# A change to a kernel

A Trainium2 kernel in raw Bass. Each change is traced through the code before it is run; then its result is given, and at the end why.

## The kernel

This version passes the check below. Parts that the changes do not touch are left out, as marked.

~~~python
from contextlib import ExitStack
import concourse.bass as bass
import numpy as np
from concourse import mybir
F32 = mybir.dt.float32
F32R = mybir.dt.float32r
I32 = mybir.dt.int32
ALU = mybir.AluOpType
ACT = mybir.ActivationFunctionType
AX_X = mybir.AxisListType.X
P = 128
TOK = 256
TT = TOK // P
D = 1024
KC = D // P
CTX = 4096
CHUNK = 512
NCHUNK = CTX // CHUNK
GROUP = 2048
# ... lines 20 to 25 left out
EXPERTS, INTER = 16, 256
# ... lines 27 to 29 left out
NIBBLES = 8
QT0, KT0 = H0 * HD0 // P, KV0 * HD0 // P
G_Q0, G_WO0, G_QKV, G_WOA, G_Q1, G_WO1 = QT0 // 2, 2 * QT0 // 4, 3 * KC // 4, 2 * KC // 4, H1 // 2, 2 * H1 // 4
# ... lines 33 to 35 left out
        self.name, self.per, self.groups, self.start, self.base, self.latent = name, per, groups, start, base, latent
# ... lines 37 to 50 left out
class Attention:
    def __init__(self, name, heads, kv, hd, keys):
        self.name, self.H, self.KV, self.hd, self.S = name, heads, kv, hd, keys
        self.per = heads // kv
        self.chunks = [min(CHUNK, keys - c) for c in range(0, keys, CHUNK)]
# ... lines 56 to 67 stand in the diff
    A0 = Attention("a0", H0, KV0, HD0, S0)
    A1 = Attention("a1", H1, KV1, HD1, S1)
    P0 = Projection("p0", KT0 + 4, 3, 0, 0, KT0 + TT)
    PK = Projection("pk", KV1, 4, P0.end, P0.base + 3 + 2 * NCHUNK, 0)
    PV = Projection("pv", 8, 4, PK.end, PK.base + 4 + 2 * NCHUNK, 0)
    def dram(name, shape):
        return nc.dram_tensor(name, shape, F32, kind="Internal").ap()
# ... lines 75 to 87 left out
    with root:
        def sb(stack, name, shape, dt=F32):
            return stack.enter_context(nc.sbuf_tensor(name, shape, dt))
        sems = {}
        def sem(name):
            if name not in sems:
                sems[name] = root.enter_context(nc.semaphore(name))
            return sems[name]
        x_res = sb(root, "x_res", [P, TT, D])
        ident = sb(root, "ident", [P, P])
        zero = sb(root, "zero", [P, 512])
        stats = sb(root, "stats", [P, TT, 2, 6])
        mv = sb(root, "mean_var", [P, TT, 2])
        nrm = sb(root, "norm_steps", [P, 4, TT])
        with ExitStack() as s_x:
            xTh = sb(s_x, "xT_high", [P, KC, TOK], F32R)
            xTl = sb(s_x, "xT_low", [P, KC, TOK], F32R)
            stage = sb(s_x, "stage", [P, 2, GROUP])
# ... lines 106 to 139 left out
            with ExitStack() as s:
# ... lines 141 to 149 left out
                    qkv = sb(r, "qkv", [P, TT, 1536])
# ... lines 151 to 163 left out
                with ExitStack() as r:
                    packed = sb(r, "packed", [P, D], I32)
                    scale_b = sb(r, "scales", [P, D])
                    bias_b = sb(r, "bias", [P, D])
# ... lines 168 to 176 left out
                with ExitStack() as r:
# ... lines 178 to 183 left out
                    toep_l = sb(r, "toeplitz_low", [P, D], F32R)
# ... lines 185 to 190 stand in the diff
                    comb = sb(r, "combine", [P, TT, EXPERTS])
                    combT = sb(r, "combineT", [EXPERTS, TOK])
# ... lines 193 to 224 left out
        pb = root.enter_context(nc.psum_tensor("banks", [P, 8, 512], F32))
# ... lines 226 to 231 left out
        BASE, n = {}, PV.base + 4 + 2 * NCHUNK
# ... lines 233 to 235 left out
        USED, n = {}, 0
# ... lines 237 to 242 left out
        def load_group(sp, at, i, dst, src):
            if not (isinstance(i, int) and at + 2 * i < 2):
                sp.wait_ge(sem("group_low"), at + 2 * i - 1)
            sp.dma_start(dst, src).then_inc(half(at % 2), 16)
        def high_group(act, at, i, dst, src):
            act.wait_ge(half(at % 2), 16 * (at // 2 + i + 1))
            act.activation(dst, src, ACT.Copy).then_inc(sem("group_high"), 1)
        def low_group(dve, at, i, dst, src, high):
# ... lines 251 to 257 stand in the diff
            weights_used(act, name, i, s)
            at, i = (BASE[name] + s, i) if at is None else (at, 0)
            high_group(act, at, i, wh[:, s], stage[:, at % 2])
        def low_weights(dve, name, i, s, at=None):
            at, i = (BASE[name] + s, i) if at is None else (at, 0)
            low_group(dve, at, i, wl[:, s], stage[:, at % 2], wh[:, s])
# ... lines 264 to 273 left out
        def stage_half(at):
            return stage[:, at % 2]
# ... lines 276 to 304 left out
        def item_before(p, i, r, part=None):
            if part == "latent":
                n, per = p.first(NCHUNK - 2) + p.per + r, p.per
# ... lines 308 to 315 left out
            return p.first(i) - p.per + last_in(p.per, r)
        def last_in(per, slot):
# ... lines 318 to 325 stand in the diff
                if p is PK:
                    if isinstance(i, int) and i == 0:
                        sp.wait_ge(sem("xT_banks"), 4)
                    if not isinstance(i, int) or i >= 2:
                        sp.wait_ge(sem("prj_out"), PK.first(i - 1))
                    sp.dma_start(rope_t[:, s], t["rope_k"][i]).then_inc(sem(f"table_loaded{s}"), 16)
# ... lines 332 to 334 left out
            def other_chunks(p):
                chunk(p, 1, 1)
                with sp.Fori(1, NCHUNK // 2) as j:
                    for s in range(2):
                        chunk(p, 2 * j + s, s)
            def stream(name, pairs, start=0):
# ... lines 341 to 350 stand in the diff
                        if kind == "q":
# ... lines 352 to 369 left out
            def output_weights(name, a, tiles_d):
                order, w = output_order(a)
                for n, (kind, g) in enumerate(order):
# ... lines 373 to 376 left out
                    else:
                        load_group(sp, at, 0, stage[:, at % 2], t["w_" + name][g])
# ... lines 379 to 384 stand in the diff
                sp.dma_start(dst[:], t[name]).then_inc(sem("s4_loaded"), 16)
            sp.dma_start(s_step[:, 0:1], t["log_step"].partition_broadcast(P)).then_inc(sem("s4_loaded"), 16)
            for n in range(2):
# ... lines 388 to 392 left out
                if n == 0:
                    sp.wait_ge(sem("zeroed"), 1)
                    sp.dma_start(kern_d[0:P].unsqueeze(0), zero[0:1, 0:P]).then_inc(sem("s4_zeros_out"), 16)
# ... lines 396 to 399 left out
            for p in (PK, PV):
                chunk(p, 0, 0)
# ... lines 402 to 409 stand in the diff
            for s in range(4):
# ... lines 411 to 413 left out
            attention(A0, q0_heads, k0_heads, v0_d)
# ... lines 415 to 424 stand in the diff
            for g in range(D // P):
# ... lines 426 to 434 stand in the diff
            attention(A1, q1_d, k1_d, v1_d)
# ... lines 436 to 446 left out
            for k in range(TT):
                sp.wait_ge(sem("out_ready"), k + 1)
                sp.dma_start(out.rearrange("o (a p) d -> p (o a) d", p=P)[:, k], x_res[:, k]).then_inc(sem("out_stored"), 16)
            sp.wait_ge(sem("out_stored"), 16 * TT)
        @block.gpsimd
        def _(pool):
            pool.memset(zero[:], 0.0).then_inc(sem("zeroed"), 1)
# ... lines 454 to 464 left out
            def p0_item(i, r):
                src = prj_o[:, r % 4]
                if r < KT0:
                    return k0_d[r, :, bass.ds(i * CHUNK, CHUNK)], src
                return v0_v[:, :, bass.ds(i * 4 + r - KT0, 1), :].rearrange("p k t d -> p (k t) d"), \
                    src[:, 0:KV0 * HD0].rearrange("p (k d) -> p k d", k=KV0)
# ... lines 471 to 503 left out
            def attention(a):
                b = abuf[a.name]
                last_k, last_v = a.NC, a.NH
# ... lines 507 to 513 stand in the diff
                        if first and m == 0:
                            pool.wait_ge(sem(a.name + "_item_split"), n)
# ... lines 516 to 535 left out
                        pool.wait_ge(sem(a.name + "_item_high"), g * a.N + n + 1)
                        pool.tensor_tensor(low, src, high, ALU.subtract).then_inc(sem(a.name + "_item_split"), 1)
# ... lines 538 to 547 left out
            attention(A1)
# ... lines 549 to 555 stand in the diff
                for j in range(4):
                    act.wait_ge(sem("xT_banks"), 4 * n + j + 1)
                    act.activation(xTh[:, 2 * j:2 * j + 2, :], pb[:, bank + j, :].rearrange("p (k n) -> p k n", k=2),
                                   ACT.Copy).then_inc(sem("xT_high"), 1)
            def split(p, i, s):
                if isinstance(i, int) and i < 2:
                    before = {"p0": None, "pk": P0, "pv": PK}[p.name]
                    if before:
                        act.wait_ge(sem("prj_item"), used(before, NCHUNK - 2 + i))
# ... lines 565 to 572 left out
            def prj_copy(p, i, r, width, part=None):
                n = p.first(NCHUNK - 1) - p.latent + r if part else p.first(i) + r
                before = slot_before(p, i, r, part)
# ... lines 576 to 591 left out
            def chunk(p, i, items=None):
                for r in items or range(p.per):
                    item(p, i, r)
# ... lines 595 to 599 left out
            def stream(name, pairs):
                with act.Fori(1, pairs) as i:
                    for s in range(2):
                        high_weights(act, name, i, s)
# ... lines 604 to 612 left out
            def attention(a, o_d):
                b = abuf[a.name]
                halves = [w // TOK for w in a.chunks]
# ... lines 616 to 631 left out
                def row_copy(v, j):
# ... lines 633 to 635 left out
                    act.activation(b["bc"][0:a.hd, :], pb[0:a.hd, 6 + j % 2, TOK:2 * TOK], ACT.Copy)\
                        .then_inc(sem(a.name + "_row_copied"), 1)
# ... lines 638 to 644 stand in the diff
                def head(v, j, first=False):
# ... lines 646 to 656 left out
                with act.Fori(1, a.KV) as g:
                    for j in range(4):
# ... lines 659 to 670 stand in the diff
# ... lines 671 to 697 left out
            def q0_item(i, s, first=False):
                act.wait_ge(sem("weights_used"), USED["q0"] + 2 * i + s + 1)
# ... lines 700 to 715 left out
# ... lines 716 to 722 stand in the diff
                for k in range(TT):
                    ins = act.activation(qkv[:, k, 512 * n:512 * n + 512], pb[:, 4 + 2 * (n % 2) + k, :], ACT.Copy)
                ins.then_inc(sem("qkv_out"), 1)
            def queries_copy(n):
                for b in (2 * n, 2 * n + 1):
                    act.wait_ge(sem("sq_banks"), b + 1)
                    act.activation(sqT[:, 2 * b:2 * b + 2, :], pb[:, b, :].rearrange("p (k n) -> p k n", k=2),
# ... lines 730 to 742 stand in the diff
# ... lines 743 to 756 left out
            for g in range(KVA):
# ... lines 758 to 760 left out
                act.activation(spT[:, g % 2, 0], pb[:, 3, :], ACT.Copy)
                act.activation(spT[:, g % 2, 1], pb[:, 4, :], ACT.Copy).then_inc(sem("self_pT_a"), 1)
# ... lines 763 to 785 stand in the diff
            with act.Fori(1, G_Q1 // 2 - 1) as i:
# ... lines 787 to 794 left out
# ... lines 795 to 813 stand in the diff
                    if not (isinstance(x, int) and x == 0):
                        act.wait_ge(sem("silu_used"), 2 * x + k - 1)
                    act.activation(sg[:, k], pb[:, 4 + 2 * par + k, 0:TOK], ACT.Sigmoid).then_inc(sem("sigmoid"), 1)
                for k in range(2):
                    act.wait_ge(sem("activated"), 2 * x + k + 1)
                    act.activation(ach[:, par, k], acf[:, k], ACT.Copy).then_inc(sem("activated_high"), 1)
# ... lines 820 to 833 left out
        def _(dve):
            done = [0]
            def link(ins):
# ... lines 837 to 848 stand in the diff
                link(dve.reciprocal(nrm[:, 1, :], nrm[:, 1, :]))
                link(dve.tensor_tensor(nrm[:, 2, :], nrm[:, 1, :], nrm[:, 1, :], ALU.mult))
                link(dve.tensor_tensor(nrm[:, 2, :], nrm[:, 2, :], nrm[:, 0, :], ALU.mult))
                link(dve.tensor_scalar(nrm[:, 2, :], nrm[:, 2, :], -0.5, 1.5, ALU.mult, ALU.add))
                link(dve.tensor_tensor(nrm[:, 2, :], nrm[:, 2, :], nrm[:, 1, :], ALU.mult))
                for k in range(TT):
# ... lines 855 to 863 stand in the diff
                    dve.tensor_tensor(xTl[:, 2 * j:2 * j + 2, :], pb[:, bank + j, :].rearrange("p (k n) -> p k n", k=2),
                                      xTh[:, 2 * j:2 * j + 2, :], ALU.subtract).then_inc(sem("xT_low"), 1)
# ... lines 866 to 871 left out
            def rope(m, before, out, src, table, cosine, swapped, dst, stored):
                dve.wait_ge(sem("swapped"), m + 1)
                if not (isinstance(before, int) and before == 0):
                    dve.wait_ge(sem(out), before)
# ... lines 876 to 880 left out
                dve.tensor_tensor(dst, cosine, swapped, ALU.add).then_inc(sem(out), 1)
# ... lines 882 to 887 left out
            def output_weights(name, a, high, low):
                order, w = output_order(a)
# ... lines 890 to 897 left out
            def add_product(name, halves, groups):
                for n in range(halves):
                    dve.wait_ge(sem("weights_used"), USED[name] + groups // halves * (n + 1))
                    for k in range(TT):
# ... lines 902 to 908 stand in the diff
# ... lines 909 to 935 left out
                def recip(v, j):
                    p = j % 2
                    dve.wait_ge(sem(a.name + "_exp"), v * a.NC + a.NC)
                    dve.tensor_reduce(b["rs"][:, p], b["sm"][:, p], AX_X, ALU.add).then_inc(sem(a.name + "_recip"), 1)
# ... lines 940 to 951 left out
                def head(v, g, j, first=False, last=False):
                    for c in range(a.NC):
# ... lines 954 to 956 left out
                        if c == 1 and not first:
                            before = 2 * g + (j - 1) // 2
# ... lines 959 to 976 stand in the diff
# ... lines 977 to 1025 left out
            def s4_roots():
# ... lines 1027 to 1075 left out
                link(dve.tensor_tensor(s_g[:, 2], s_g[:, 2], s_g[:, 3], ALU.add))
# ... lines 1077 to 1088 stand in the diff
            xT_low(0, bank=4)
# ... lines 1090 to 1116 left out
            with dve.Fori(1, G_Q0 // 2) as i:
                for s in range(2):
                    low_weights(dve, "q0", i, s)
            phase(dve, 2)
# ... lines 1121 to 1128 stand in the diff
                lo, heads = 16 * n, 16 if n < 2 else KVA
# ... lines 1130 to 1142 left out
                    link(ins)
# ... lines 1144 to 1155 stand in the diff
                for j in range(2, GA):
# ... lines 1157 to 1198 left out
            self_normalise(KVA - 1)
# ... lines 1200 to 1213 stand in the diff
                                       ALU.arith_shift_right))
# ... lines 1215 to 1236 stand in the diff
            with dve.Fori(1, G_Q1 // 2 - 1) as i:
# ... lines 1238 to 1248 left out
            dve.wait_ge(sem("gate_high"), 1)
# ... lines 1250 to 1270 stand in the diff
                return ap.unsqueeze(2).broadcast_to([P, TT, EXPERTS])
# ... lines 1272 to 1288 left out
            link(dve.tensor_tensor(lg[:, 6], lg[:, 6], wide(lm[:, 5]), ALU.mult))
# ... lines 1290 to 1303 stand in the diff
                    n = 2 * x + k
# ... lines 1305 to 1332 left out
            dve.wait_ge(sem("weights_used"), USED["moe"] + G_MOE)
# ... lines 1334 to 1338 left out
        def _(pe):
            def product(dst, wh_, wl_, xh_, xl_, start, stop):
                pe.matmul(dst, wh_, xh_, start=start, stop=False)
                pe.matmul(dst, wh_, xl_, start=False, stop=False)
                return pe.matmul(dst, wl_, xh_, start=False, stop=stop)
# ... lines 1344 to 1353 left out
            def weights_ready(name, i, s):
                pe.wait_ge(sem("group_low"), BASE[name] + 2 * i + s + 1)
            def bank_free(p, i, r, part=None):
                before = item_before(p, i, r, part)
                if before is not None:
                    pe.wait_ge(sem("prj_out"), before + 1)
# ... lines 1360 to 1365 stand in the diff
                                      c == 0, c == KC - 1)
                    else:
                        at = P * (r - KT0)
                        ins = values0(r, x[0][:, at:at + P], x[1][:, at:at + P], c)
                ins.then_inc(sem("prj_item"), 1)
# ... lines 1371 to 1399 left out
            def chunk_ready(p, i, s):
                at, n = context_groups(p, i, s)[1]
                pe.wait_ge(sem("group_low"), at + 2 * n + 1)
            def chunk(p, item, i, s):
                chunk_ready(p, i, s)
                for r in range(p.per):
                    item(i, s, r)
# ... lines 1407 to 1417 left out
                                pe.wait_ge(sem("xT_low"), 4 * turned + c // 2 + 1)
                            ins = product(pb[0:rows, 4 + s, TOK * h:TOK * h + TOK], w[0][:, c, h, 0:rows],
                                          w[1][:, c, h, 0:rows], xTh[:, c], xTl[:, c], c == 0, c == KC - 1)
                    ins.then_inc(sem("weights_used"), 1)
# ... lines 1422 to 1426 left out
            def rows_times(name, halves, tiles, high, low, rows, order, after=None, turned=None):
                n = 0
                for c in range(halves):
                    for t0 in range(0, tiles, 4):
# ... lines 1431 to 1437 left out
                        for m in range(4):
                            if turned is not None and c == 0 and m % 2 == 0:
                                pe.wait_ge(sem("xT_low"), 4 * turned + (t0 + m) // 2 + 1)
# ... lines 1441 to 1445 left out
                        ins.then_inc(sem("weights_used"), 1)
# ... lines 1447 to 1449 left out
            def attention(a):
                b = abuf[a.name]
                halves = [w // TOK for w in a.chunks]
                def scores(v, g, j, c):
# ... lines 1454 to 1462 stand in the diff
                        q = [b[x][:, j, P * k:P * k + P] for x in ("qh", "ql")]
# ... lines 1464 to 1476 left out
                def values(v, g, j, c):
# ... lines 1478 to 1484 stand in the diff
                        for i in range(2):
# ... lines 1486 to 1512 left out
                for j in range(4):
# ... lines 1514 to 1537 stand in the diff
            with pe.Fori(1, NCHUNK // 2 - 1) as j:
# ... lines 1539 to 1627 left out
            for n in range(NIBBLES):
                pe.wait_ge(sem("xT_low"), 4 * 3 + n // 2 + 1)
                pe.wait_ge(sem("ffn_low"), n + 1)
                for k in range(TT):
                    for c in range(2):
# ... lines 1633 to 1639 stand in the diff
            attention(A1)
# ... lines 1641 to 1648 left out
            for k in range(TT):
                for c in range(2):
                    tiles = 4 * c + 4
                    for m in range(tiles):
                        lo = max(512 * c, P * m)
                        if k == 0 and m % 2 == 0:
                            pe.wait_ge(sem("xT_low"), 4 * 5 + m // 2 + 1)
# ... lines 1656 to 1662 stand in the diff
                for c in range(KC):
                    if k == 0 and c % 2 == 0:
# ... lines 1665 to 1675 stand in the diff
# ... lines 1676 to 1680 left out
# ... lines 1681 to 1696 stand in the diff
                pe.wait_ge(sem("activated_low"), 2 * x + 2)
                for m in range(2):
                    for k in range(TT):
                        for c in range(2):
                            a = [y[:, par, m, P * k:P * k + P] for y in (ach, acl)]
# ... lines 1702 to 1709 stand in the diff
# ... lines 1710 to 1763 left out
    a["w_q0"] = two_tiles(i["L0_xattn_Wq"].T)
# ... lines 1765 to 1792 left out
    order = [gu[0, 0], gu[0, 1]]
# ... lines 1794 to 1810 left out
~~~

## The check

Each version is built for the chip and then run in the instruction-level simulator with its race detector on. The run must end, and the outputs must be finite and agree with the reference within bounds. A version can fail by a data race, a semaphore race, a deadlock, NaN or inf, wrong values, a read of memory that it has not written, or a refusal by the build. The simulator fills memory that was never written with NaN and refuses most reads of bytes that still belong to an earlier tile.

## Change 1, to the kernel above

~~~diff
--- before.py
+++ after.py
@@ -56,12 +56,15 @@
         self.NC = len(self.chunks)
         self.NH = keys // (2 * P)
         self.NI = -(-keys // 1024)
-        self.items = [("q", j) for j in range(self.per - 1)] + [("k", m) for m in range(self.NI)]
-        self.items += [("q", self.per - 1)] + [("v", m) for m in range(self.NI)]
+        q, k, v = ([(x, j) for j in range(n)] for x, n in (("q", self.per), ("k", self.NI), ("v", self.NI)))
+        self.items = q[:-1] + k + q[-1:] + v
+        self.first_items = q[:1] + k + q[1:] + v
         self.N = len(self.items)
         assert self.per == 4 and self.N % 2 == 0
-    def at(self, kind, m):
-        return self.items.index((kind, m))
+    def order(self, g):
+        return self.first_items if isinstance(g, int) and g == 0 else self.items
+    def at(self, kind, m, g):
+        return self.order(g).index((kind, m))
     def keys_of(self, m):
         return min(1024, self.S - 1024 * m)
 def build(nc, t, out):
@@ -185,6 +188,7 @@
                     gw = sb(r, "gate_w", [P, P])
                     gwh = sb(r, "gate_w_high", [P, P], F32R)
                     gwl = sb(r, "gate_w_low", [P, P], F32R)
+                    zero_r = sb(r, "zero_rounded", [P, 512], F32R)
                     iota = sb(r, "expert_index", [P, TT, EXPERTS])
                     lg = sb(r, "router", [P, 8, TT, EXPERTS])
                     lm = sb(r, "router_scalars", [P, 8, TT])
@@ -251,7 +255,7 @@
             dve.wait_ge(sem("group_high"), at + 2 * i + 1)
             dve.tensor_tensor(dst, src, high, ALU.subtract).then_inc(sem("group_low"), 1)
         def weights_used(e, name, i, s):
-            before = USED[name] + (2 * i + s - 1 if not (isinstance(i, int) and i == 0) else 0)
+            before = USED[name] + 2 * i + s - 1
             if not (isinstance(before, int) and before <= 0):
                 e.wait_ge(sem("weights_used"), before)
         def high_weights(act, name, i, s, at=None):
@@ -318,8 +322,6 @@
             return max(range(slot, per, 4))
         @block.sync
         def _(sp):
-            sp.dma_start(x_res[:], t["x"].rearrange("o (a p) d -> p (o a) d", p=P)).then_inc(sem("x_loaded"), 16)
-            sp.dma_start(ident[:], t["ident"]).then_inc(sem("ident_loaded"), 16)
             def chunk(p, i, s):
                 for g, (at, n) in enumerate(context_groups(p, i, s)):
                     load_group(sp, at, n, stage_half(at), t["ctxT"][i, g])
@@ -341,10 +343,13 @@
                 with sp.Fori(start, pairs) as i:
                     for s in range(2):
                         load_group(sp, BASE[name] + s, i, stage[:, (BASE[name] + s) % 2], t["w_" + name][2 * i + s])
+            def first_weights(name):
+                for s in range(2):
+                    load_group(sp, BASE[name] + s, 0, stage_half(BASE[name] + s), t["w_" + name][s])
             def attention(a, q_d, k_d, v_d):
                 b = abuf[a.name]
                 def group(g):
-                    for n, (kind, m) in enumerate(a.items):
+                    for n, (kind, m) in enumerate(a.order(g)):
                         s = n % 2
                         if not (isinstance(g, int) and g == 0 and n < 2):
                             sp.wait_ge(sem(a.name + "_item_split"), g * a.N + n - 1)
@@ -379,6 +384,8 @@
             for g, (at, _) in enumerate(context_groups(P0, 0, 0)):
                 load_group(sp, at, 0, stage_half(at), t["ctxT"][0, g])
                 matrix_in(P0, g)
+            sp.dma_start(x_res[:], t["x"].rearrange("o (a p) d -> p (o a) d", p=P)).then_inc(sem("x_loaded"), 16)
+            sp.dma_start(ident[:], t["ident"]).then_inc(sem("ident_loaded"), 16)
             matrix_in(P0, 2)
             for dst, name in ((s_lam, "lam"), (s_vec, "s4_vec"), (s_vct, "vct"), (s_bp, "bp"), (s_cs, "co_si"),
                               (s_w, "twiddle"), (s_f, "dft")):
@@ -402,8 +409,7 @@
                 for g in range(p.groups):
                     matrix_in(p, g)
                 other_chunks(p)
-            for s in range(2):
-                load_group(sp, BASE["q0"] + s, 0, stage[:, (BASE["q0"] + s) % 2], t["w_q0"][s])
+            first_weights("q0")
             phase(sp, 1)
             stream("q0", G_Q0 // 2, 1)
             phase(sp, 2)
@@ -415,10 +421,11 @@
             phase(sp, 3)
             heads_stored(A0)
             output_weights("wo0", A0, o0_tiles)
+            first_weights("qkv")
             sp.wait_ge(sem("wo0_added"), 2)
             sp.dma_start(sa_cs[:], t["rope_self"]).then_inc(sem("self_tables"), 16)
             sp.dma_start(causal[:], t["causal"]).then_inc(sem("self_tables"), 16)
-            stream("qkv", G_QKV // 2)
+            stream("qkv", G_QKV // 2, 1)
             stream("woa", G_WOA // 2)
             sp.wait_ge(sem("xT_low"), 4 * 3)
             sp.dma_start(packed[:], t["packed"]).then_inc(sem("ffn_loaded"), 16)
@@ -426,9 +433,10 @@
                 n = P // NIBBLES
                 sp.dma_start(scale_b[n * g:n * g + n, :], t["scaleT"][g].partition_broadcast(n)).then_inc(sem("ffn_loaded"), 16)
             sp.dma_start(bias_b[:], t["bias"].partition_broadcast(P)).then_inc(sem("ffn_loaded"), 16)
+            first_weights("q1")
             sp.wait_ge(sem("ffn_added"), 2)
             sp.dma_start(q1_t[:], t["rope_q"]).then_inc(sem("q1_table_loaded"), 16)
-            stream("q1", G_Q1 // 2)
+            stream("q1", G_Q1 // 2, 1)
             phase(sp, 4)
             for s in range(2):
                 sp.wait_ge(sem(f"q1_stored{s}"), 16 * (G_Q1 // 2))
@@ -507,7 +515,7 @@
                 count = [len(a.items[s::2]) for s in range(2)]
                 def group(g):
                     first = isinstance(g, int) and g == 0
-                    for n, (kind, m) in enumerate(a.items):
+                    for n, (kind, m) in enumerate(a.order(g)):
                         s = n % 2
                         if first and kind != "v":
                             continue
@@ -549,7 +557,7 @@
             phase(pool, 5)
         @block.scalar
         def _(act):
-            def sqrt_and_halves(n):
+            def deviation(n):
                 act.wait_ge(sem("variance"), n)
                 act.activation(nrm[:, 1, :], nrm[:, 0, :], ACT.Sqrt).then_inc(sem("deviation"), 1)
             def xT_high(n, bank=0):
@@ -638,7 +646,7 @@
                 def store(v, j):
                     act.wait_ge(sem(a.name + "_normed"), v + 1)
                     act.dma_start(o_d[v], b["ot"][0:a.hd, j % 2]).then_inc(sem(f"{a.name}_o_stored{j % 2}"), 16)
-                for n, (kind, m) in enumerate(a.items[0:a.at("v", 0)]):
+                for n, (kind, m) in enumerate(a.first_items[0:a.at("v", 0, 0)]):
                     act.wait_ge(sem(f"{a.name}_item_loaded{n % 2}"), 16 * (n // 2 + 1))
                     high, _, src = first_item(a, kind, m, n % 2)
                     act.activation(high, src, ACT.Copy).then_inc(sem(a.name + "_item_high"), 1)
@@ -659,12 +667,12 @@
                         head(4 * g + j, j)
                 row_copy(a.H - 1, 1)
                 store(a.H - 1, 1)
-            sqrt_and_halves(1)
             groups = context_groups(P0, 0, 0)
             high_group(act, groups[0][0], 0, context(ctx_h, 0, 0, 0), stage_half(groups[0][0]))
             matrix_high(P0, 0)
             high_group(act, groups[1][0], 0, context(ctx_h, 0, 0, 1), stage_half(groups[1][0]))
             matrix_high(P0, 1)
+            deviation(1)
             matrix_high(P0, 2)
             split(P0, 1, 1)
             xT_high(0, bank=4)
@@ -716,7 +724,9 @@
             attention(A0, o0_d)
             phase(act, 3)
             output_weights("wo0", A0, a0h)
-            sqrt_and_halves(2)
+            high_weights(act, "qkv", 0, 0)
+            deviation(2)
+            high_weights(act, "qkv", 0, 1)
             xT_high(1)
             def qkv_copy(n):
                 act.wait_ge(sem("weights_used"), USED["qkv"] + 2 * (n + 1))
@@ -730,13 +740,16 @@
                                    ACT.Copy).then_inc(sem("sqT"), 1)
             for n in range(3):
                 for s in range(2):
-                    high_weights(act, "qkv", n, s)
+                    if n > 0:
+                        high_weights(act, "qkv", n, s)
                 if n >= 1:
                     qkv_copy(n - 1)
                 if n == 2:
                     queries_copy(0)
             qkv_copy(2)
             queries_copy(1)
+            for s in range(2):
+                high_weights(act, "woa", 0, s)
             act.wait_ge(sem("self_keys_zeroed"), 1)
             for b in range(4):
                 act.wait_ge(sem("sk_turned"), b + 1)
@@ -763,23 +776,26 @@
                 if g + 1 < KVA:
                     self_exps(g + 1)
             xT_high(2)
-            for i in range(2):
-                for s in range(2):
-                    high_weights(act, "woa", i, s)
-            sqrt_and_halves(3)
-            xT_high(3)
-            for n in range(NIBBLES):
+            def nibble_high(n):
                 act.wait_ge(sem("dequantised"), n + 1)
                 if n >= 2:
                     act.wait_ge(sem("ffn_used"), n - 1)
                 act.activation(fh[:, n % 2], wd[:, n % 2], ACT.Copy).then_inc(sem("ffn_high"), 1)
-            sqrt_and_halves(4)
+            for s in range(2):
+                high_weights(act, "woa", 1, s)
+            for n in range(2):
+                nibble_high(n)
+            high_weights(act, "q1", 0, 0)
+            deviation(3)
+            high_weights(act, "q1", 0, 1)
+            xT_high(3)
+            for n in range(2, NIBBLES):
+                nibble_high(n)
+            deviation(4)
             xT_high(4)
             def q1_item(i, s, first=False):
                 swap_halves(("weights_used", USED["q1"] + 2 * i + s + 1), None if first else ("q1_out", 2 * i + s - 1),
                             pb[:, 4 + s, :], q1_s[:, s])
-            for s in range(2):
-                high_weights(act, "q1", 0, s)
             for s in range(2):
                 high_weights(act, "q1", 1, s)
                 q1_item(0, s, first=True)
@@ -795,19 +811,20 @@
             act.wait_ge(sem("s4_toeplitz"), 1)
             act.activation(toep_h[:].rearrange("p (a n) -> p a n", a=2), pb[:, 0:2, :], ACT.Copy).then_inc(sem("toep_high"), 1)
             act.wait_ge(sem("router_loaded"), 48)
+            act.activation(zero_r[:], zero[:], ACT.Copy)
             act.activation(gwh[:], gw[:], ACT.Copy).then_inc(sem("gate_high"), 1)
             output_weights("wo1", A1, a1h)
-            sqrt_and_halves(5)
+            deviation(5)
             xT_high(5)
-            sqrt_and_halves(6)
+            for s in range(2):
+                high_weights(act, "moe", 0, s)
+            deviation(6)
             xT_high(6)
             act.wait_ge(sem("logits_max"), 1)
             for k in range(TT):
                 ins = act.activation(lg[:, 1, k], lg[:, 0, k], ACT.Exp, bias=lm[:, 0, k:k + 1],
                                      accum_out=lm[:, 1, k:k + 1])
             ins.then_inc(sem("router_exp"), 1)
-            for s in range(2):
-                high_weights(act, "moe", 0, s)
             def activate(x, par):
                 for k in range(2):
                     act.wait_ge(sem("weights_used"), USED["moe"] + (k + 1 if isinstance(x, int) and x == 0 else 3 * x + k))
@@ -837,12 +854,12 @@
                 done[0] += 1
                 ins.then_inc(sem("dve_chain"), 1)
                 dve.wait_ge(sem("dve_chain"), done[0])
+            def half_stats(k, c):
+                return dve.bn_stats(stats[:, k, c], x_res[:, k, 512 * c:512 * c + 512])
             def norm_stats(n):
                 for k in range(TT):
-                    for c in range(2):
-                        ins = dve.bn_stats(stats[:, k, c], x_res[:, k, 512 * c:512 * c + 512])
-                    link(ins)
-                    link(dve.bn_aggr(mv[:, k], stats[:, k]))
+                    ins = dve.bn_aggr(mv[:, k], stats[:, k])
+                link(ins)
                 dve.tensor_scalar(nrm[:, 0, :], mv[:, :, 1], EPS, None, ALU.add).then_inc(sem("variance"), 1)
             def norm_rows(n, rows):
                 dve.wait_ge(sem("deviation"), n)
@@ -855,9 +872,6 @@
                     ins = dve.tensor_scalar(rows[:, k], x_res[:, k], mv[:, k, 0:1], nrm[:, 2, k:k + 1],
                                             ALU.subtract, ALU.mult)
                 ins.then_inc(sem("rows_ready"), 1)
-            def layernorm(n):
-                norm_stats(n)
-                norm_rows(n, xn)
             def xT_low(n, bank=0):
                 for j in range(4):
                     dve.wait_ge(sem("xT_high"), 4 * n + j + 1)
@@ -902,7 +916,10 @@
                         cols = x_res[:, k, 512 * n:512 * n + 512]
                         ins = dve.tensor_tensor(cols, cols, pb[:, 4 + 2 * (n % 2) + k, :], ALU.add)
                     ins.then_inc(sem(name + "_added"), 1)
-                dve.wait_ge(sem(name + "_added"), halves)
+                    dve.wait_ge(sem(name + "_added"), n + 1)
+                    for k in range(TT):
+                        ins = half_stats(k, n)
+                link(ins)
             def attention(a):
                 b = abuf[a.name]
                 halves = [w // TOK for w in a.chunks]
@@ -959,18 +976,17 @@
                             normalise(v - 1, j + 1, None if isinstance(before, int) and before <= 0 else before)
                     recip(v, j)
                 def item_low(n):
-                    kind, m = a.items[n]
+                    kind, m = a.first_items[n]
                     high, low, src = first_item(a, kind, m, n % 2)
                     dve.wait_ge(sem(a.name + "_item_high"), n + 1)
                     dve.tensor_tensor(low, src, high, ALU.subtract).then_inc(sem(a.name + "_item_split"), 1)
-                ready = a.at("k", 0) + 2
-                for n in range(ready):
-                    item_low(n)
+                ready = 0
                 for c in range(a.NC):
                     if c % 2 == 0:
-                        for n in range(ready, min(ready + 1, a.at("v", 0))):
+                        more = min(ready + {0: 4, 2: 2, 4: 2}.get(c, 1), a.at("v", 0, 0))
+                        for n in range(ready, more):
                             item_low(n)
-                        ready += 1
+                        ready = more
                     evac(0, 0, c)
                 dve.wait_ge(sem("ident_loaded"), 16)
                 for j in range(4):
@@ -1077,12 +1093,16 @@
                 dve.tensor_reduce(s_gr[:, 0], s_g[:, 0], AX_X, ALU.add)
                 link(dve.tensor_reduce(s_gr[:, 1], s_g[:, 2], AX_X, ALU.add))
                 dve.sem_inc(sem("s4_half"), 1)
-            dve.wait_ge(sem("x_loaded"), 16)
-            norm_stats(1)
             groups = context_groups(P0, 0, 0)
             for g, (at, _) in enumerate(groups):
                 low_group(dve, at, 0, context(ctx_l, 0, 0, g), stage_half(at), context(ctx_h, 0, 0, g))
                 matrix_low(P0, g)
+            dve.wait_ge(sem("x_loaded"), 16)
+            for k in range(TT):
+                for c in range(2):
+                    ins = half_stats(k, c)
+            link(ins)
+            norm_stats(1)
             matrix_low(P0, 2)
             norm_rows(1, xn1)
             split(P0, 1, 1)
@@ -1121,8 +1141,11 @@
             attention(A0)
             phase(dve, 3)
             output_weights("wo0", A0, a0h, a0l)
+            low_weights(dve, "qkv", 0, 0)
             add_product("wo0", 2, G_WO0)
-            layernorm(2)
+            norm_stats(2)
+            norm_rows(2, xn)
+            low_weights(dve, "qkv", 0, 1)
             xT_low(1)
             def self_rope(n):
                 dve.wait_ge(sem("qkv_out"), n + 1)
@@ -1144,12 +1167,15 @@
                 dve.sem_inc(sem("self_rows"), 1)
             for i in range(G_QKV // 2):
                 for s in range(2):
-                    low_weights(dve, "qkv", i, s)
+                    if i > 0:
+                        low_weights(dve, "qkv", i, s)
                 if i == 0:
                     dve.wait_ge(sem("self_tables"), 32)
                 else:
                     self_rope(i - 1)
             self_rope(2)
+            for s in range(2):
+                low_weights(dve, "woa", 0, s)
             dve.wait_ge(sem("self_keys_zeroed"), 1)
             for b in range(4):
                 dve.wait_ge(sem("sk_turned"), b + 1)
@@ -1200,14 +1226,7 @@
             dve.wait_ge(sem("self_out"), KVA)
             dve.sem_inc(sem("rows_ready"), 1)
             xT_low(2)
-            for i in range(2):
-                for s in range(2):
-                    low_weights(dve, "woa", i, s)
-            add_product("woa", 2, G_WOA)
-            layernorm(3)
-            xT_low(3)
-            dve.wait_ge(sem("ffn_loaded"), 16 * 10)
-            for n in range(NIBBLES):
+            def nibble_low(n):
                 if n >= 2:
                     dve.wait_ge(sem("ffn_low"), n - 1)
                 link(dve.tensor_scalar(nib[:, n % 2], packed[:], 4 * n, 28, ALU.logical_shift_left,
@@ -1215,22 +1234,39 @@
                 dve.tensor_tensor(wd[:, n % 2], nib[:, n % 2], scale_b[:], ALU.mult).then_inc(sem("dequantised"), 1)
                 dve.wait_ge(sem("ffn_high"), n + 1)
                 dve.tensor_tensor(fl[:, n % 2], wd[:, n % 2], fh[:, n % 2], ALU.subtract).then_inc(sem("ffn_low"), 1)
-            dve.wait_ge(sem("ffn_used"), NIBBLES)
+            for s in range(2):
+                low_weights(dve, "woa", 1, s)
+            dve.wait_ge(sem("ffn_loaded"), 16 * 10)
+            for n in range(2):
+                nibble_low(n)
+            low_weights(dve, "q1", 0, 0)
+            add_product("woa", 2, G_WOA)
+            norm_stats(3)
+            norm_rows(3, xn)
+            low_weights(dve, "q1", 0, 1)
+            xT_low(3)
+            for n in range(2, NIBBLES):
+                nibble_low(n)
             for k in range(TT):
-                link(dve.tensor_tensor(x_res[:, k], x_res[:, k], bias_b[:], ALU.add))
+                ins = dve.tensor_tensor(x_res[:, k], x_res[:, k], bias_b[:], ALU.add)
+            link(ins)
+            for k in range(TT):
+                dve.wait_ge(sem("ffn_used"), NIBBLES + k)
                 link(dve.tensor_tensor(x_res[:, k].rearrange("p (a n) -> p a n", a=2),
                                        x_res[:, k].rearrange("p (a n) -> p a n", a=2),
                                        pb[:, 4 + 2 * k:6 + 2 * k, :], ALU.add))
                 dve.sem_inc(sem("ffn_added"), 1)
-            layernorm(4)
+                for c in range(2):
+                    ins = half_stats(k, c)
+            link(ins)
+            norm_stats(4)
+            norm_rows(4, xn)
             xT_low(4)
             dve.wait_ge(sem("q1_table_loaded"), 16)
             def q1_rope(i, s, first=False):
                 n = 2 * i + s
                 rope(PK.per * NCHUNK + n, n, "q1_out", pb[:, 4 + s, :], q1_t, q1_c[:], q1_s[:, s], q1_o[:, s],
                      None if first else (f"q1_stored{s}", 16 * i))
-            for s in range(2):
-                low_weights(dve, "q1", 0, s)
             for s in range(2):
                 low_weights(dve, "q1", 1, s)
                 q1_rope(0, s, first=True)
@@ -1250,21 +1286,28 @@
             dve.tensor_tensor(gwl[:], gw[:], gwh[:], ALU.subtract).then_inc(sem("gate_low"), 1)
             output_weights("wo1", A1, a1h, a1l)
             add_product("wo1", 2, G_WO1)
-            layernorm(5)
+            norm_stats(5)
+            norm_rows(5, xn)
             xT_low(5)
+            for s in range(2):
+                low_weights(dve, "moe", 0, s)
             dve.wait_ge(sem("s4_D_loaded"), 16)
             for k in range(TT):
                 link(dve.scalar_tensor_tensor(x_res[:, k], xn[:, k], s_d[:, 0:1], x_res[:, k], ALU.mult, ALU.add))
-            dve.wait_ge(sem("s4_item"), 1)
             for k in range(TT):
+                dve.wait_ge(sem("s4_item"), k + 1)
                 link(dve.tensor_tensor(x_res[:, k].rearrange("p (a n) -> p a n", a=2),
                                        x_res[:, k].rearrange("p (a n) -> p a n", a=2),
                                        pb[:, 2 * k:2 * k + 2, :], ALU.add))
                 dve.sem_inc(sem("s4_added"), 1)
-            layernorm(6)
+                for c in range(2):
+                    ins = half_stats(k, c)
+            link(ins)
+            norm_stats(6)
+            norm_rows(6, xn)
             xT_low(6)
             dve.wait_ge(sem("logits"), 1)
-            link(dve.tensor_copy(lg[:, 0], pb[:, 4, 0:TT * EXPERTS].rearrange("p (k n) -> p k n", k=TT)))
+            link(dve.tensor_copy(lg[:, 0], pb[:, 6, 0:TT * EXPERTS].rearrange("p (k n) -> p k n", k=TT)))
             dve.tensor_reduce(lm[:, 0], lg[:, 0], AX_X, ALU.max, negate=True).then_inc(sem("logits_max"), 1)
             dve.wait_ge(sem("router_exp"), 1)
             def wide(ap):
@@ -1290,14 +1333,12 @@
             dve.tensor_tensor(comb[:], lg[:, 4], lg[:, 6], ALU.add).then_inc(sem("combine"), 1)
             dve.memset(combB[:, EXPERTS:], 1.0)
             dve.wait_ge(sem("combine_turned"), 1)
-            dve.tensor_copy(combT[:], pb[0:EXPERTS, 4, 0:TOK]).then_inc(sem("combineT"), 1)
+            dve.tensor_copy(combT[:], pb[0:EXPERTS, 7, 0:TOK]).then_inc(sem("combineT"), 1)
             for n in range(EXPERTS // 2):
                 dve.wait_ge(sem("combine_rows"), n + 1)
                 dve.tensor_copy(combB[:, 2 * n:2 * n + 2, :], pb[:, n % 4, :].rearrange("p (a n) -> p a n", a=2))\
                     .then_inc(sem("combine_copied"), 1)
             dve.wait_ge(sem("combine_copied"), EXPERTS // 2)
-            for s in range(2):
-                low_weights(dve, "moe", 0, s)
             def activate(x, par):
                 first = isinstance(x, int) and x == 0
                 for k in range(2):
@@ -1360,6 +1401,8 @@
             def p0_item(i, s, r):
                 bank_free(P0, i, r)
                 for c in range(KC):
+                    if isinstance(i, int) and i == r == 0 and c == KC // 2:
+                        chunk_ready(P0, 0, 0)
                     x = [y[:, s, c] for y in (ctx_h, ctx_l)]
                     if r < KT0:
                         ins = product(pb[:, r % 4, :], res_h[:, 2 + r, c], res_l[:, 2 + r, c], x[0], x[1],
@@ -1454,9 +1497,9 @@
                     first = isinstance(v, int) and v == 0
                     s, w, at = (j * a.NC + c) % 2, a.chunks[c], CHUNK * c
                     if c == 0:
-                        pe.wait_ge(sem(a.name + "_item_split"), g * a.N + a.at("q", j) + 1)
+                        pe.wait_ge(sem(a.name + "_item_split"), g * a.N + a.at("q", j, g) + 1)
                     if j == 0 and c % 2 == 0:
-                        pe.wait_ge(sem(a.name + "_item_split"), g * a.N + a.at("k", c // 2) + 1)
+                        pe.wait_ge(sem(a.name + "_item_split"), g * a.N + a.at("k", c // 2, g) + 1)
                     if not (first and c < 2):
                         pe.wait_ge(sem(a.name + "_evacuated"), v * a.NC + c - 1)
                     for k in range(TT):
@@ -1478,7 +1521,7 @@
                     for m in range(2 * c, 2 * c + halves[c]):
                         s = (j * a.NH + m) % 2
                         if j == 0 and m % 4 == 0:
-                            pe.wait_ge(sem(a.name + "_item_split"), g * a.N + a.at("v", m // 4) + 1)
+                            pe.wait_ge(sem(a.name + "_item_split"), g * a.N + a.at("v", m // 4, g) + 1)
                         if m == 0 and not (isinstance(v, int) and v < 2):
                             pe.wait_ge(sem(a.name + "_normed"), v - 1)
                         pe.wait_ge(sem(a.name + "_pT_low"), v * a.NH + m + 1)
@@ -1514,24 +1557,27 @@
                     head(a.H - 4 + j, a.KV - 1, j, last=(j == 3))
                 values(a.H - 1, a.KV - 1, 3, a.NC - 1)
                 row(a.H - 1, 1)
-            pe.wait_ge(sem("ident_loaded"), 16)
-            chunk_ready(P0, 0, 0)
             for r in range(P0.per):
                 matrix_ready(P0, r // 2 if r < KT0 else 2)
                 p0_item(0, 0, r)
                 if r == 3:
+                    pe.wait_ge(sem("ident_loaded"), 16)
                     turn_rows(0, src=xn1, bank=4)
             pe.wait_ge(sem("xT_low"), 4)
             pe.wait_ge(sem("s4_loaded"), 16 * 8)
             for n in range(2):
                 ins = pe.matmul(pb[:, 4, n:n + 1], s_vct[:, n], s_bp[:], start=True, stop=True)
             ins.then_inc(sem("s4_B"), 1)
+            chunk_ready(P0, 1, 1)
+            for r in range(KT0):
+                p0_item(1, 1, r)
             pe.wait_ge(sem("s4_fractions"), 1)
             for c in range(KC):
                 ins = pe.matmul(pb[:, 5, 8 * c:8 * c + 8], s_num[:, c // 4, P * (c % 4):P * (c % 4) + P],
                                 s_v8[:].rearrange("p a b -> p (a b)"), start=True, stop=True)
             ins.then_inc(sem("s4_sums"), 1)
-            chunk(P0, p0_item, 1, 1)
+            for r in range(KT0, P0.per):
+                p0_item(1, 1, r)
             pe.wait_ge(sem("s4_half"), 1)
             pe.matmul(pb[:, 6, 0:8], s_f[:, 0], s_gr[:, 0], start=True, stop=False)
             pe.matmul(pb[:, 6, 0:8], s_f[:, 1], s_gr[:, 1], start=False, stop=True).then_inc(sem("s4_time"), 1)
@@ -1633,7 +1679,8 @@
                         x = [y[:, n, P * k:P * k + P] for y in (xTh, xTl)]
                         w = [y[:, n % 2, 512 * c:512 * c + 512] for y in (fh, fl)]
                         ins = product(pb[:, 4 + 2 * k + c, :], x[0], x[1], w[0], w[1], n == 0, n == NIBBLES - 1)
-                ins.then_inc(sem("ffn_used"), 1)
+                    if k == 1 or n == NIBBLES - 1:
+                        ins.then_inc(sem("ffn_used"), 1)
             turn_rows(4)
             heads_of("q1", G_Q1, HD1, "q1_out", turned=4)
             phase(pe, 4)
@@ -1656,7 +1703,7 @@
                         w = [y[:, lo - P * m:512 * c + 512 - P * m] for y in (toep_h, toep_l)]
                         x = [y[:, m, P * k:P * k + P] for y in (xTh, xTl)]
                         ins = product(pb[:, 2 * k + c, lo - 512 * c:512], x[0], x[1], w[0], w[1], m == 0, m == tiles - 1)
-            ins.then_inc(sem("s4_item"), 1)
+                ins.then_inc(sem("s4_item"), 1)
             turn_rows(6)
             pe.wait_ge(sem("gate_low"), 1)
             for k in range(TT):
@@ -1665,11 +1712,22 @@
                         pe.wait_ge(sem("xT_low"), 4 * 6 + c // 2 + 1)
                     x = [y[:, c, P * k:P * k + P] for y in (xTh, xTl)]
                     w = [y[:, EXPERTS * c:EXPERTS * c + EXPERTS] for y in (gwh, gwl)]
-                    ins = product(pb[:, 4, EXPERTS * k:EXPERTS * k + EXPERTS], x[0], x[1], w[0], w[1], c == 0, c == KC - 1)
+                    ins = product(pb[:, 6, EXPERTS * k:EXPERTS * k + EXPERTS], x[0], x[1], w[0], w[1], c == 0, c == KC - 1)
             ins.then_inc(sem("logits"), 1)
+            def gate_up(x, par, pair, first, k):
+                s = first % 2
+                weights_ready("moe", pair + first // 2, s)
+                w = [y[:, s].rearrange("p (c u n) -> p c u n", c=KC, u=2) for y in (wh, wl)]
+                for u in range(2):
+                    for c in range(KC):
+                        ins = product(pb[:, 4 + 2 * par + k, TOK * u:TOK * u + TOK], w[0][:, c, u], w[1][:, c, u],
+                                      xTh[:, c], xTl[:, c], c == 0, c == KC - 1)
+                ins.then_inc(sem("weights_used"), 1)
+            for k in range(2):
+                gate_up(0, 0, 0, k, k)
             pe.wait_ge(sem("combine"), 1)
             for k in range(TT):
-                ins = pe.transpose(pb[0:EXPERTS, 4, P * k:P * k + P], comb[:, k], ident[:])
+                ins = pe.transpose(pb[0:EXPERTS, 7, P * k:P * k + P], comb[:, k], ident[:])
             ins.then_inc(sem("combine_turned"), 1)
             pe.wait_ge(sem("combineT"), 1)
             for n in range(EXPERTS // 2):
@@ -1681,16 +1739,7 @@
             pe.wait_ge(sem("combine_copied"), EXPERTS // 2)
             pe.wait_ge(sem("zeroed"), 1)
             for n in range(4):
-                pe.matmul(pb[:, n, :], zero[:, 0:P], zero[:], start=True, stop=False)
-            def gate_up(x, par, pair, first, k):
-                s = first % 2
-                weights_ready("moe", pair + first // 2, s)
-                w = [y[:, s].rearrange("p (c u n) -> p c u n", c=KC, u=2) for y in (wh, wl)]
-                for u in range(2):
-                    for c in range(KC):
-                        ins = product(pb[:, 4 + 2 * par + k, TOK * u:TOK * u + TOK], w[0][:, c, u], w[1][:, c, u],
-                                      xTh[:, c], xTl[:, c], c == 0, c == KC - 1)
-                ins.then_inc(sem("weights_used"), 1)
+                pe.matmul(pb[:, n, :], zero_r[:, 0:P], zero_r[:], start=True, stop=False)
             def down(x, par, pair, first, last=False):
                 s = first % 2
                 weights_ready("moe", pair + first // 2, s)
@@ -1702,8 +1751,6 @@
                             w = [y[:, s, D * m + 512 * c:D * m + 512 * c + 512] for y in (wh, wl)]
                             ins = product(pb[:, 2 * k + c, :], a[0], a[1], w[0], w[1], False, last and m == 1)
                 ins.then_inc(sem("weights_used"), 1)
-            for k in range(2):
-                gate_up(0, 0, 0, k, k)
             with pe.Fori(0, ALL_EXPERTS // 2 - 1) as j:
                 for q in range(2):
                     x, pair = 2 * j + q + 1, 3 * j + 1
~~~

### Trace

1. The hunks, in order.
- `Attention`: adds `first_items` (q0, k.., q1..q3, v) beside `items`; `at` takes `g`.
- `zero_r` [P,512] F32R added after `gate_w_low`, 2 KiB a partition.
- `weights_used`: `before = USED[name] + 2 * i + s - 1` for all i.
- SP: x and ident loads moved behind the first two P0 groups and matrices; `first_weights` added for q0, qkv, q1; `stream` starts at 1 for qkv and q1.
- SP, Pool: `a.order(g)`. ACT, DVE: `first_items` in the first group.
- ACT: `deviation`; weights of qkv, woa, q1 and moe rounded earlier; nibbles 0 and 1 before norm 3; `zero_r` written.
- DVE: `half_stats` in `add_product` and after the ffn and s4 adds; weight lows moved to match; logits read from bank 6, combine from bank 7.
- PE: `chunk_ready` moved into `p0_item`; ident wait at r == 3; P0 chunk 1 split around `s4_sums`; `ffn_used` and `s4_item` incremented per k at the end; first `gate_up` pair moved before `combine`.

2. `weights_used`. For q0 the start is apparently 0, so `before` is -1 or 0 and no wait is emitted, as earlier. For qkv with G_WO0 weights before it: s=0 waits USED-1, s=1 waits USED. Two slots, item n reuses the slot of item n-2, and item n-2 is done at count n-1, so the formula is exact if the preceding stream ended on slot 1. G_QKV = 6, G_WOA = 4; both even. G_Q1 runs in pairs. The wo slots are not printed, but `2 * H // 4` with four heads per group is even. DVE's `wl` write follows `group_high`, which ACT gives only after that wait. Closed.

3. Start. Does the x load form a cycle? SP issues group 0, matrix 0, group 1, matrix 1, then x; those loads need at most the low splits of earlier stage positions, and DVE performs them before `dve.wait_ge(sem("x_loaded"), 16)`. ACT runs both groups and both matrices, then `deviation(1)`, then matrix 2; DVE does `norm_stats(1)`, then `matrix_low(P0, 2)`, then `norm_rows`. The orders agree. No cycle.

4. `p0_item(0, 0, 0)`: c = 0..3 use context group 0 (GROUP 2048 = 4 x 512). PE first passes `matrix_ready(P0, 0)`; DVE makes matrix 0 low after `low_group` of group 0, so group 0 is written. At c = 4 `chunk_ready(P0, 0, 0)` covers group 1. For r > 0 program order carries it. `ident` is first used by `turn_rows(0, ...)`, directly after `ident_loaded`. Closed.

5. P0 chunk 1, r < KT0 now precedes the `s4_fractions` wait. PE holds `bank_free` on chunk 0's last items, at most items 4..7, copied by ACT. Would ACT hold those behind something fed by `s4_sums`? The ACT lines after `xT_high(0, bank=4)` are left out. The s4 matmuls use banks 4, 5 and 6, the items banks 0..3, so no bank is shared. Nothing printed makes a cycle.

6. Attention, taking five k items: `first_items` is q0 (0), k0..k4 (1..5), q1..q3 (6..8), v from 9; v positions equal those of `items`. DVE: c=0 splits 0..3, c=2 splits 4,5, c=4 splits 6,7, c=6 splits 8. PE head 0: c=2 needs k1, count 3; c=4 needs k2, count 4; c=6 needs k3, count 5; c=8 needs k4, count 6. Every one is split at or before DVE's evacuation of c=2, so none waits for its own evacuation. With four k items: 0..3, 4..5, 6..7, complete at c=4. DVE's splits end at c=6, exactly as under the old schedule (5, 6, 7, 8, 9). SP's `item_split` waits and the slot `n % 2` follow position, so the new order stays paired. For later groups `order(g)` returns `items`. Whether PE's first group passes an int 0 lies in lines left out; `first` on `v` shows that head 0 at least is peeled.

7. wo0 to qkv. ACT: high qkv(0,0), `deviation(2)`, high qkv(0,1). DVE: low qkv(0,0), adds, norm, low qkv(0,1). High (0,0) needs seven of eight PE products (or the equivalent count), which need no DVE add: the halves have banks 4,5 and 6,7. SP's `first_weights("qkv")` precedes the `wo0_added` wait. It proceeds.

8. `add_product`: n=0 adds columns 0..511, waits `_added` 1, then statistics of half 0; n=1 likewise. The last `link` covers the in-order earlier ones, and `bn_aggr` follows it. The Trainium skill calls VectorE strict FIFO but says a read after write needs a semaphore; the `_added` wait and `link` supply both. `bn_aggr` pair: last linked, then `tensor_scalar`. Closed.

9. woa and ffn. SP waits `xT_low` 12, which is `xT_low(2)` complete, then issues ten DMAs; DVE has passed that point before `ffn_loaded` 160. ACT order: woa 1, nibbles 0 and 1, q1(0,0), `deviation(3)`, q1(0,1). DVE order is the same. Nibbles 0 and 1 fill both slots without `ffn_used`. q1(0,0) needs three woa products; PE has its weights from both pairs. `first_weights("q1")` sits before `ffn_added`, so no cycle through that wait.

10. `ffn_used`: n=0..6 give one each (7), n=7 gives two: 8 after k=0, 9 after k=1. ACT's largest wait is n-1 = 6. DVE waits 8, then 9. At 8 it reads banks 4,5 while PE writes 6,7: the Trainium skill's PSUM page allows different banks at once. The bias adds are linked before the product adds. Closed.

11. `s4_item`: 1 after k=0 (banks 0,1), 2 after k=1 (banks 2,3); DVE reads `2 * k`. `turn_rows(6)` overwrites these only after `rows_ready`, which follows both adds.

12. Router. Logits go to bank 6, the copy reads bank 6; combine transposes into 7, the copy reads 7. `gate_up(0, ...)` writes 4 and 5, idle since `add_product` of wo1. Its `xTh`/`xTl` reads follow the `xT_low` 4*6+4 wait, its weights `weights_ready`. ACT and DVE now round moe 0 after xT 5, by which time wo1 has used its slots. Banks 6,7 are written next by par 1, after the `combineT` wait. The SP lines that load moe are left out.

13. `zero_r`: ACT copies it ahead of `gwh`, whose `gate_high` DVE awaits before `gate_low`, which PE awaits. Does ACT read `zero` without a wait on `zeroed`? SP waits `zeroed` before the kernel-zero DMA, and ACT later waits on weight DMAs that SP issues after that, so the memset is ordered. The F32R output is written by a rounding copy, as `gwh` is. The space total cannot be formed; growth is 2 KiB.

14. Weighing. No fault is found in the printed lines. The riskiest accesses are DVE's early read of banks 4,5 in the ffn, closed by `dve.wait_ge(sem("ffn_used"), NIBBLES + k)`, and the reordered first items, closed by `a.at("k", c // 2, g)`. The remaining doubt is the unprinted ACT order around s4 and the space for `zero_r`. The forecast is a pass.

Verdict before the run: it passes the check (chance of passing: 82 in 100).

### Result

The version passed the check.

## Why change 1 passed

A near version deadlocked:

~~~text
DeadlockException: Deadlock detected!
simulate(): machine quiescent with 52 timeline(s) still parked — deadlock:
  core 0 I-15287: parked on SemWait { wait: SyncWait { sync_type: semaphore, id: 205, ant_name: Some("rows_ready"), wait_mode: sem_ge_imm, wait_value: Some(2), wait_reg: None }, receive_overhead_ns: 29 }
  core 0 I-207
~~~

From that version to this one:

~~~diff
--- before.py
+++ after.py
@@ -344,4 +344,7 @@
                     for s in range(2):
                         load_group(sp, BASE[name] + s, i, stage[:, (BASE[name] + s) % 2], t["w_" + name][2 * i + s])
+            def first_weights(name):
+                for s in range(2):
+                    load_group(sp, BASE[name] + s, 0, stage_half(BASE[name] + s), t["w_" + name][s])
             def attention(a, q_d, k_d, v_d):
                 b = abuf[a.name]
@@ -407,6 +410,5 @@
                     matrix_in(p, g)
                 other_chunks(p)
-            for s in range(2):
-                load_group(sp, BASE["q0"] + s, 0, stage[:, (BASE["q0"] + s) % 2], t["w_q0"][s])
+            first_weights("q0")
             phase(sp, 1)
             stream("q0", G_Q0 // 2, 1)
@@ -420,8 +422,9 @@
             heads_stored(A0)
             output_weights("wo0", A0, o0_tiles)
+            first_weights("qkv")
             sp.wait_ge(sem("wo0_added"), 2)
             sp.dma_start(sa_cs[:], t["rope_self"]).then_inc(sem("self_tables"), 16)
             sp.dma_start(causal[:], t["causal"]).then_inc(sem("self_tables"), 16)
-            stream("qkv", G_QKV // 2)
+            stream("qkv", G_QKV // 2, 1)
             stream("woa", G_WOA // 2)
             sp.wait_ge(sem("xT_low"), 4 * 3)
@@ -431,7 +434,8 @@
                 sp.dma_start(scale_b[n * g:n * g + n, :], t["scaleT"][g].partition_broadcast(n)).then_inc(sem("ffn_loaded"), 16)
             sp.dma_start(bias_b[:], t["bias"].partition_broadcast(P)).then_inc(sem("ffn_loaded"), 16)
+            first_weights("q1")
             sp.wait_ge(sem("ffn_added"), 2)
             sp.dma_start(q1_t[:], t["rope_q"]).then_inc(sem("q1_table_loaded"), 16)
-            stream("q1", G_Q1 // 2)
+            stream("q1", G_Q1 // 2, 1)
             phase(sp, 4)
             for s in range(2):
~~~

The change holds because SP now issues the first weight pair ahead of a wait that DVE can meet only after using at least the first of that pair.

DVE runs `low_weights(dve, "qkv", 0, 0)` before `add_product("wo0", 2, G_WO0)`. That split waits for `group_high`. ACT gives it after `act.wait_ge(half(at % 2), ...)`, so SP must already have loaded the stage half. `wo0_added` is raised inside `add_product`.

`first_weights("qkv")` stands before `sp.wait_ge(sem("wo0_added"), 2)`, so the chain starts. Its two loads need the `group_low` counts of earlier items, and no `wo0_added`.

In the near version the load sat behind that wait, in `stream("qkv", G_QKV // 2)`. SP waited for the adds, DVE for ACT, and ACT for SP's DMA. No norm 2 followed. The message shows an instruction parked on `rows_ready` 2, the count that norm 2's rows would give; it is likely PE's next `turn_rows`. The printed part of the message does not name SP, ACT or DVE.

The same cycle would have followed at `low_weights(dve, "q1", 0, 0)` before `add_product("woa", 2, G_WOA)`, with SP held at `ffn_added` 2; `first_weights("q1")` prevents it (not run, since the first cycle stops the machine). The rule comes from the code: a wait must not precede a load that its own increment depends on.

On a chip. No chip run of this version is shown, and a pass in the simulator leaves that open.

The trace in hindsight. The forecast was right. Step 7 decided it: it places `first_weights("qkv")` before the `wo0_added` wait, which is what the near version lacks; step 9 does the same for q1 and `ffn_added`. Step 2 gives `2 * H // 4` for both wo streams, but the code has `2 * QT0 // 4` for wo0, a size that is not printed; the pass shows no fault there. Step 7's "seven of eight" rests on a size that is not printed, as step 5's "items 4..7" does. Step 14 ranks the bank read and the reordered items as riskiest and leaves out the load-order cycle that the near run shows. The pass settles for the simulator the doubts left open on ACT's order around s4, the int 0 for PE's first group, and the space for `zero_r`.

To carry over. When a weight split is moved ahead of a step on the consuming engines, check that the loading queue issues that weight before any wait which only that step can satisfy.
